# A change to a kernel

A Trainium2 kernel in raw Bass. Each change is traced through the code before it is run; then its result is given, and at the end why.

## The inputs

From the reference program:

~~~python
kernel_name = 'mk_recurrent_d1_jaxref_r4_85f685'
_drawn_inputs = setup_inputs
def setup_inputs(seed: int=0):
    np.random.seed(seed)
    _w = jnp.asarray
    def _L0_attn_setup():
        import jax, jax.numpy as jnp
        import numpy as np
        B, S, D, H = (2, 512, 512, 16)
        HD = D // H
        NEG = jnp.float32(-1000000000.0)
        key = jax.random.key(seed)
        ks = jax.random.split(key, 6)
        slopes = np.array([2 ** (-8.0 * (i + 1) / H) for i in range(H)], dtype=np.float32)
        return {'hidden_states': jax.random.normal(ks[0], (B, S, D), jnp.float32), 'qkv_w': jax.random.normal(ks[1], (3 * D, D), jnp.float32) * (1.0 / np.sqrt(D)), 'qkv_b': jax.random.normal(ks[2], (3 * D,), jnp.float32) * 0.01, 'out_w': jax.random.normal(ks[3], (D, D), jnp.float32) * (1.0 / np.sqrt(D)), 'out_b': jax.random.normal(ks[4], (D,), jnp.float32) * 0.01, 'alibi_slopes': jnp.asarray(slopes)}
    _L0_attn_in = _L0_attn_setup()
    def _L0_ffn_setup():
        import jax, jax.numpy as jnp
        import numpy as np
        B, S, H, E, K, I = (2, 256, 512, 32, 8, 192)
        key = jax.random.key(seed)
        ks = jax.random.split(key, 5)
        scaled = lambda k, shp, fan: jax.random.normal(k, shp, jnp.float32) * fan ** (-0.5)
        return {'hidden_states': jax.random.normal(ks[0], (B, S, H), jnp.float32), 'router_w': scaled(ks[1], (E, H), H), 'w_gate': scaled(ks[2], (E, H, I), H), 'w_up': scaled(ks[3], (E, H, I), H), 'w_down': scaled(ks[4], (E, I, H), I)}
    _L0_ffn_in = _L0_ffn_setup()
    _d = {'L0_attn_hidden_states': _L0_attn_in['hidden_states'], 'L0_attn_qkv_w': _L0_attn_in['qkv_w'], 'L0_attn_qkv_b': _L0_attn_in['qkv_b'], 'L0_attn_out_w': _L0_attn_in['out_w'], 'L0_attn_out_b': _L0_attn_in['out_b'], 'L0_attn_alibi_slopes': _L0_attn_in['alibi_slopes'], 'L0_ffn_router_w': _L0_ffn_in['router_w'], 'L0_ffn_w_gate': _L0_ffn_in['w_gate'], 'L0_ffn_w_up': _L0_ffn_in['w_up'], 'L0_ffn_w_down': _L0_ffn_in['w_down']}
    _x0 = _d['L0_attn_hidden_states']
    _d['L0_attn_hidden_states'] = jax.random.normal(jax.random.fold_in(jax.random.key(seed), 1), (2, 1024, 512), dtype=_x0.dtype)
    del _x0
    return _d
def setup_inputs(seed=0):
    import zlib
    import numpy as np
    out = dict(_drawn_inputs(seed))
    spreads = {}
    factors = {'L0_attn_qkv_b': 40.9, 'L0_attn_out_b': 44.5}
    for name, (base, spread) in spreads.items():
        noise = np.random.default_rng([zlib.crc32(name.encode()), seed]).standard_normal(out[name].shape)
        drawn = base * np.exp(spread * noise) if base else spread * noise
        out[name] = jnp.asarray(drawn.astype(out[name].dtype))
    for name, factor in factors.items():
        out[name] = (out[name] * factor).astype(out[name].dtype)
    return out
~~~

## The kernel

This version passes the check below. Parts that the changes do not touch are left out, as marked.

~~~python
from contextlib import ExitStack
import concourse.bass as bass
from concourse import mybir
ALU = mybir.AluOpType
ACT = mybir.ActivationFunctionType
AX_X = mybir.AxisListType.X
F32 = mybir.dt.float32
F16 = mybir.dt.float16
I32 = mybir.dt.int32
U32 = mybir.dt.uint32
SX = 16.0
SW = 64.0
UNSCALE = 1.0 / (SX * SW)
SROUTE = 4096.0
def attention_times_moe_kernel(nc, x, qkv_w, qkv_b, out_w, out_b, slopes, router_w, w_gate, w_up, w_down, out):
    B, S, D = x.shape
    H = slopes.shape[0]
    HD = D // H
    E, _, I = w_gate.shape
    P = 128
    T = B * S
    NT = T // P
    C = D // P
    QT = S // P
    RQ = 3 * D // P
    RO = D // P
    NTOK = 512
    TG = T // NTOK
    SUB = NTOK // P
# ... lines 30 to 36 stand in the diff
    NW = C * 2 * 2 * I + 4 * D
    WSLOTS = 3
    WD = C * 2 * 2 * I
    assert IB == 64 and TG == 4 and C == 4 and QT == 8 and B == 2
    x_t = x.rearrange("b (t p) d -> p (b t) d", p=P)
    out_t = out.rearrange("b (t p) d -> p (b t) d", p=P)
    qkvw_t = qkv_w.rearrange("(r p) d -> p r d", p=P)
    outw_t = out_w.rearrange("(r p) d -> p r d", p=P)
    qk_dram = nc.dram_tensor("qk_parts", [2, 2 * D, T], F16, kind="Internal").ap()
    o_dram = nc.dram_tensor("o_sums", [D, T], F32, kind="Internal").ap()
    den_dram = nc.dram_tensor("o_dens", [H, T], F32, kind="Internal").ap()
    rden_dram = nc.dram_tensor("o_rdens", [H, T], F32, kind="Internal").ap()
    x_tab = nc.dram_tensor("x_parts", [T, 2 * D], F16, kind="Internal").ap()
    w_tab = nc.dram_tensor("w_parts", [E, P, NW], F16, kind="Internal").ap()
    y_tab = nc.dram_tensor("y_slots", [NB * P, D], F32, kind="Internal").ap()
    with ExitStack() as ctx:
        def sb(name, shape, dt=F32):
            return ctx.enter_context(nc.sbuf_tensor(name, shape, dt))
        def sem(name):
            return ctx.enter_context(nc.semaphore(name))
        bank = ctx.enter_context(nc.psum_tensor("bank", [P, 8, 512], F32))
        ident = sb("ident", [P, P])
        wT = [sb(f"wT{i}", [P, C, RQ + RO, P], F16) for i in range(2)]
        rT = [sb(f"rT{i}", [P, C, E], F16) for i in range(2)]
        xT_all = sb("xT_all", [P, 2, C, NT, P], F16)
        xT = [xT_all[:, i, :, :, :] for i in range(2)]
        wbuf = xT_all[:, :, :, :, :].rearrange("p i c t q -> p (i c t q)")
        wraw = wbuf[:, 0:8192].bitcast(F32)
        wg_raw, wu_raw = (wraw[:, i * C * I:(i + 1) * C * I].rearrange("p (c i) -> p c i", c=C) for i in range(2))
        wda_raw, wdb_raw = (wraw[:, 2 * C * I + i * D:2 * C * I + (i + 1) * D] for i in range(2))
# ... lines 67 to 83 left out
        scratch = sb("scratch", [P, SCRATCH])
# ... lines 85 to 89 left out
        mn = sb("mn", [P, QT])
        NR = H * T // P
        rden = sb("rden", [P, NR])
        ident16 = sb("ident16", [P, P], F16)
        identh = sb("identh", [P, P], F16)
        later = sb("later", [P, P], F16)
        q_off = sb("q_off", [P, QT, QT])
        k_bias4 = sb("k_bias4", [P, 4])
        k_bias = sb("k_bias", [P, H])
        rows_f = sb("rows_f", [P, QT, QT])
        rows16 = sb("rows16", [P, QT, QT, 3], F16)
# ... lines 101 to 108 left out
        def carve(at, shape, dt=F32):
            n = 1
            for d in shape[1:]:
                n *= d
            words = n if dt == F32 else n // 2
            v = scratch[:, at:at + words]
            if dt != F32:
                v = v.bitcast(dt)
            if len(shape) == 3:
                v = v.rearrange("p (a b) -> p a b", a=shape[1])
            return v, at + words
        at = 0
        wst, xn, qk_f, qk_p = [], [], [], [[], []]
        for i in range(4):
            v, at = carve(at, [P, D]); wst.append(v)
        for i in range(2):
            v, at = carve(at, [P, D]); xn.append(v)
        for i in range(4):
            v, at = carve(at, [P, NTOK]); qk_f.append(v)
        for j in range(2):
            for i in range(4):
                v, at = carve(at, [P, NTOK], F16); qk_p[j].append(v)
        rl, at = carve(at, [P, NT, E])
        rr, at = carve(at, [P, NT, E])
        x16 = []
        for i in range(2):
            v, at = carve(at, [P, 2, D], F16); x16.append(v)
        below, at = carve(at, [P, E, E])
        iota3, at = carve(at, [P, 3, NB])
        thr, at = carve(at, [P, NT])
        tok_id, at = carve(at, [P, NT])
# ... lines 140 to 146 stand in the diff
            n = 1
            for d in shape[1:]:
                n *= d
            words = n if dt != F16 else n // 2
            v = xfree[:, at:at + words]
            if dt != F32:
                v = v.bitcast(dt)
            if len(shape) == 3:
                v = v.rearrange("p (a b) -> p a b", a=shape[1])
            return v, at + words
        mask16, at = carve_x(at, [P, NT, E], F16)
        carry, at = carve_x(at, [P, NT + 1, E])
        val, at = carve_x(at, [P, NT, E])
        over, at = carve_x(at, [P, E, NT])
        nblk, at = carve_x(at, [P, E])
        first, at = carve_x(at, [P, E])
        base, at = carve_x(at, [P, E])
        s8f, at = carve_x(at, [P, NT, K])
        w8, at = carve_x(at, [P, NT, K])
        blk_i, at = carve_x(at, [P, NT * K], I32)
        low_i, at = carve_x(at, [P, NT * K], I32)
        blk_f, at = carve_x(at, [P, NT * K])
        low_f, at = carve_x(at, [P, NT * K])
        tab_f, at = carve_x(at, [P, NB])
        payload, at = carve_x(at, [P, NT * K, 3], F16)
        rhs, oh = [], []
        for i in range(2):
            v, at = carve_x(at, [P, 4, 3 * NB], F16); rhs.append(v)
            v, at = carve_x(at, [P, 4, P], F16); oh.append(v)
        assert at <= NT * D
        eq = v_flat[:, 0:NT * K * E].rearrange("p (t k e) -> p t k e", t=NT, k=K)
        cmp_e = v_flat[0:1, 0:NB * (E - 1)].rearrange("p (b e) -> p b e", b=NB)
        at = 0
        qs, ks, pr, alibi = [], [], [], []
        for i in range(2):
            v, at = carve(at, [P, S], F16); qs.append(v)
            v, at = carve(at, [P, S], F16); ks.append(v)
        for i in range(2):
            qs.append(wbuf[:, (5 + i) * S:(6 + i) * S])
            ks.append(wbuf[:, 8192 + (5 + i) * S:8192 + (6 + i) * S])
        assert S >= 2 * (2 * C * I + 2 * D) // 5 and 5 * S >= NW
        tb, at = carve(at, [P, S])
        for i in range(2):
# ... lines 190 to 202 stand in the diff
            v, at = carve(at, [P, 2 * D], F16); xg.append(v)
        for i in range(2):
            v, at = carve(at, [P, 2 * C, P], F16); xb.append(v)
            v, at = carve(at, [P, D]); ysb.append(v)
            v, at = carve(at, [P, 3, P], F16); h16.append(v)
            v, at = carve(at, [P, 3, P], F16); hT.append(v)
        tA, at = carve(at, [P, I])
        h_f, at = carve(at, [P, I])
        rb = []
        assert at <= SCRATCH - 2 * D, at
        at = SCRATCH - 2 * D
        for i in range(2):
            v, at = carve(at, [P, C, P]); rb.append(v)
        at = 0
        ya = []
        oT, on, xr, th, ga, fin = [], [], [], [], [], []
        for i in range(2):
            v, at = carve(at, [P, C, P], F16)
            w, at = carve(at, [P, C, P], F16); oT.append([v, w])
            v, at = carve(at, [P, C, P]); on.append(v)
            v, at = carve(at, [P, D]); ya.append(v)
            v, at = carve(at, [P, D]); xr.append(v)
            v, at = carve(at, [P, D]); th.append(v)
            v, at = carve(at, [P, D]); ga.append(v)
            v, at = carve(at, [P, D]); fin.append(v)
        const_ld = [sem(f"const_ld{i}") for i in range(6)]
        x_ld = [sem(f"x_ld{i}") for i in range(4)]
        wst_ld = [sem(f"wst_ld{i}") for i in range(4)]
        ident_ok = sem("ident_ok")
        tp_full = sem("tp_full")
# ... lines 233 to 236 left out
        rstd_ok = sem("rstd_ok")
# ... lines 238 to 241 left out
        qkf_free = sem("qkf_free")
        qk_hi = sem("qk_hi")
        qk_st = [sem(f"qk_st{i}") for i in range(4)]
# ... lines 245 to 247 left out
        consts_ok = sem("consts_ok")
        kb_ok = sem("kb_ok")
        dch = sem("dch")
        pch = sem("pch")
        kch = sem("kch")
        qk_in = [sem(f"qk_in{i}") for i in range(4)]
        slope_rel = sem("slope_rel")
        alibi_ok = sem("alibi_ok")
# ... lines 256 to 287 left out
        v_free = sem("v_free")
# ... lines 289 to 322 left out
        NPROJ = 8 * TG
        HEADS = B * H
        PAIR = [(hh, b) for hh in range(2) for b in range(B)]
        NL = len(PAIR)
        AUG = 3 * HD
        KR = AUG + 3 * QT
        @block.sync
        def _(sp):
            for s in range(TG):
                sp.sem_inc(qk_st[s], 16)
# ... lines 333 to 337 left out
            for i in range(4):
                sp.dma_start(o_all[:, 4 * i:4 * i + 4, :], x_t[:, 4 * i:4 * i + 4, :]).then_inc(x_ld[i], 16)
            sp.dma_start(qk_bias[:, :], qkv_b[0:2 * D].rearrange("(r p) -> p r", p=P),
                         allow_slow_non_contiguous=True).then_inc(const_ld[0], 16)
            sp.dma_start(v_bias[:, :], qkv_b[2 * D:3 * D].partition_broadcast(P)).then_inc(const_ld[1], 16)
            sp.dma_start(o_bias[:, :], out_b.partition_broadcast(P)).then_inc(const_ld[2], 16)
            sp.dma_start(slope[:, :], slopes.partition_broadcast(P)).then_inc(const_ld[3], 16)
            sp.dma_start(rwst[:, :], router_w).then_inc(const_ld[4], 16)
            for s in range(4):
                sp.dma_start(wst[s], qkvw_t[:, s, :]).then_inc(wst_ld[s], 16)
            with sp.Fori(0, RQ // 4 - 1) as g:
                for s in range(4):
                    sp.wait_ge(tp_full, g * 4 + (s + 1))
                    sp.dma_start(wst[s], qkvw_t[:, bass.ds(g * 4 + (s + 4), 1), :].rearrange("p r d -> p (r d)"))\
                        .then_inc(wst_ld[s], 16)
            for s in range(RO):
                sp.wait_ge(tp_full, RQ + s - 3)
                sp.dma_start(wst[s], outw_t[:, s, :]).then_inc(wst_ld[s], 16)
            with sp.Fori(0, NT // 2) as g:
                for s in range(2):
                    sp.wait_ge(x_lo_ok, g * 2 + (s + 3))
                    sp.dma_start(x_tab[bass.ds((g * 2 + s) * P, P), :], x16[s].rearrange("p j d -> p (j d)"))\
                        .then_inc(x16_st[s], 16)
            for s in range(2):
                sp.wait_ge(x16_st[s], NT // 2 * 16 + 16)
            with sp.Fori(0, 8) as r:
                for s in range(TG):
                    sp.wait_ge(qkf_free, r * 4 + (s + 5))
                    for j in range(2):
                        sp.dma_start(qk_dram[j, bass.ds(r * P, P), s * NTOK:(s + 1) * NTOK],
# ... lines 368 to 374 stand in the diff
                for k, j in enumerate((0, 0, 1)):
                    sp.dma_start(qs[l][HD * k:HD * (k + 1), :],
                                 qk_dram[j, bass.ds(row, HD), tok]).then_inc(qk_in[l], 16)
                for k, j in enumerate((0, 1, 0)):
                    sp.dma_start(ks[l][HD * k:HD * (k + 1), :],
                                 qk_dram[j, bass.ds(row + D, HD), tok]).then_inc(qk_in[l], 16)
            def store_head(h, b):
                tok = slice(b * S, (b + 1) * S)
                sp.wait_ge(o_out, h * 2 + (b + 2))
                sp.dma_start(o_dram[bass.ds(h * HD, HD), tok], o_sb[b][0:HD, :]).then_inc(o_st[b], 16)
                sp.dma_start(den_dram[bass.ds(h, 1), tok], o_sb[b][HD:HD + 1, :]).then_inc(o_st[b], 16)
            def load_weights(e):
                sp.dma_start(wg_raw, w_gate[bass.ds(e, 1), :, :].rearrange("e (c p) i -> p (e c) i", p=P))\
                    .then_inc(wraw_ld, 16)
                sp.dma_start(wu_raw, w_up[bass.ds(e, 1), :, :].rearrange("e (c p) i -> p (e c) i", p=P))\
                    .then_inc(wraw_ld, 16)
                sp.dma_start(wda_raw, w_down[bass.ds(e, 1), 0:IA, :].rearrange("e p d -> p (e d)"))\
                    .then_inc(wraw_ld, 16)
                for k in range(2):
                    sp.dma_start(wdb_raw[IB * k:IB * (k + 1), :],
                                 w_down[bass.ds(e, 1), IA:I, :].rearrange("e p d -> p (e d)"))\
                        .then_inc(wraw_ld, 16)
            def store_weights(e):
                sp.wait_ge(w16_lo, e + 1)
                sp.dma_start(w_tab[bass.ds(e, 1), :, :].rearrange("e p f -> p (e f)"), w16).then_inc(w_st, 16)
            def four_heads(g, tail):
                for l, (hh, b) in enumerate(PAIR):
                    if not tail:
                        sp.wait_ge(st_full, g * (NL * QT) + (l + 1) * QT)
                        load_head(g + 1, l)
                    store_weights(g * NL + l)
                    if not (tail and l == NL - 1):
# ... lines 407 to 416 stand in the diff
            four_heads(H // 2 - 1, True)
            for b in range(B):
                sp.wait_ge(o_st[b], 32 * H + 32)
            sp.dma_start(o_T, o_dram.rearrange("(c p) t -> p c t", p=P)).then_inc(ot_ld, 16)
            sp.dma_start(rden[:, :], den_dram.rearrange("h (a k) -> (h a) k", k=NR)).then_inc(den_ld, 16)
            sp.wait_ge(o_out, HEADS + 1)
            sp.wait_ge(w_st, E * 16 + 16)
            def load_slot(g, s):
                e = g * WSLOTS + s
                free_at = sp.value_load(slot_wait[0:1, bass.ds(e, 1)], min_val=1, max_val=NB + 2)
                sp.wait_ge(y_full, free_at)
                sp.sem_inc(sp_seen, 1)
                sp.dma_start(wslot[:, s, :], w_tab[bass.ds(e, 1), :, :].rearrange("e p f -> p (e f)"))\
                    .then_inc(w_ld, 16)
                sp.wait_ge(w_ld, g * (16 * WSLOTS) + (16 * s + 16))
                sp.sem_inc(sp_seen, 1)
            with sp.Fori(0, E // WSLOTS) as g:
                for s in range(WSLOTS):
                    load_slot(g, s)
            for s in range(E % WSLOTS):
                load_slot(E // WSLOTS, s)
            sp.wait_ge(rden_ok, 1)
            sp.dma_start(rden_dram.rearrange("h (a k) -> (h a) k", k=NR), rden[:, :]).then_inc(rden_st, 16)
            sp.wait_ge(rden_st, 16)
            def load_rden(g):
                for s in range(2):
                    sp.wait_ge(on_ok, g * 2 + (s + 1))
                    for q in range(P // HD):
                        rows = rden_dram.rearrange("(c q) t -> q c t", c=C)[q:q + 1, :, bass.ds((g * 2 + s) * P, P)]\
                            .broadcast_to([HD, C, P])
# ... lines 447 to 449 left out
            def output_dma(g, tail):
# ... lines 451 to 453 left out
                if not tail:
# ... lines 455 to 464 left out
        def _(pe):
# ... lines 466 to 485 left out
            pe.wait_ge(const_ld[4], 16)
# ... lines 487 to 517 left out
            for s in range(TG):
                qk_tile(0, s)
            pe.wait_ge(pch, 4)
# ... lines 521 to 525 left out
            with pe.Fori(0, 3) as r:
                for s in range(TG):
                    qk_tile(r + 1, s)
            with pe.Fori(0, 4) as r:
                for s in range(TG):
                    qk_tile(r + 4, s)
                    list_step(r * 4 + s, s % 2)
            pe.wait_ge(proj_free, NPROJ + 4)
            with pe.Fori(0, NT // 4) as g:
                for s in range(4):
                    pe.wait_ge(v_free, g * 4 + (s + 1))
# ... lines 537 to 544 left out
            pe.wait_ge(v_free, NT + 4)
            def scores(n, g, l, k):
                i = QT - 1 - k
                if k == 0:
                    pe.wait_ge(qk_in[l], g * 96 + 96)
                pe.wait_ge(s_free, n * QT + (k if k > QT // 2 else k + 1))
# ... lines 551 to 553 left out
                for a in range(0, keys, 512):
                    w = min(512, keys - a)
                    ins = pe.matmul(bank[:, a // 512 if k < QT // 2 else k % 2, 0:w], qs[l][0:AUG, i * P:(i + 1) * P],
                                    ks[l][0:AUG, a:a + w], start=True, stop=True)
                ins.then_inc(s_full, 1)
            def shift_rows(n):
                pe.wait_ge(rows_ok, n + 1)
                t = bank[:, 0, :].bitcast(F16)
                for i in range(QT):
                    ins = pe.transpose(t[0:3 * QT, i * P:(i + 1) * P],
                                       rows16[:, i, :, :].rearrange("p j r -> p (j r)"), identh[:, :])
                ins.then_inc(rows_t, 1)
            def scores_t(n, l, j):
                if j == 0:
                    pe.wait_ge(rows_in, n + 2)
                pe.wait_ge(p_ok, n * QT + (j + 1))
                queries = S - j * P
                for a in range(0, queries, 512):
                    w = min(512, queries - a)
                    ins = pe.matmul(bank[:, 2 + 2 * (j % 2) + a // 512, 0:w], ks[l][0:KR, j * P:(j + 1) * P],
                                    qs[l][0:KR, j * P + a:j * P + a + w], start=True, stop=a > 0)
                    if a == 0:
                        ins = pe.matmul(bank[:, 2 + 2 * (j % 2), 0:P], ident16[:, :], later[:, :],
                                        start=False, stop=True)
                ins.then_inc(st_full, 1)
            def values(n, l, j):
                pe.wait_ge(p_ok, n * QT + (j + 3))
                if j == 0:
                    pe.wait_ge(v_ok, n + 1)
                    pe.wait_ge(o_out, n + 1)
                for half in range(2):
                    a, z = max(j * P, half * 512), (half + 1) * 512
                    if a < z:
                        ins = pe.matmul(bank[0:HD + 1, 6 + half, a - half * 512:512], v_cur[l % 2][:, j, :],
                                        pr[j % 2][:, a - j * P:z - j * P], start=(j == 0),
                                        stop=(j == 4 * half + 3))
                ins.then_inc(pv_done, 1)
            def four_heads(g, tail):
                for l, (hh, b) in enumerate(PAIR):
                    n = g * NL + l
                    more = not (tail and l == NL - 1)
                    g1, l1 = g + (l + 1) // NL, (l + 1) % NL
                    for j in range(QT):
                        if more and 0 < 2 * j <= QT:
                            scores(n + 1, g1, l1, 2 * j - 1)
                        if more and j == 0:
                            scores(n + 1, g1, l1, 0)
                        if more and j == 6:
                            shift_rows(n + 1)
                        scores_t(n, l, j)
                        if more and 0 < 2 * j < QT:
                            scores(n + 1, g1, l1, 2 * j)
# ... lines 606 to 612 stand in the diff
            with pe.Fori(0, H // 2 - 1) as g:
                four_heads(g, False)
            four_heads(H // 2 - 1, True)
            pe.wait_ge(o_out, HEADS + 1)
            def turn_block(g4, q):
                s = q % 2
                pe.wait_ge(xg_ld[q], g4 * 16 + 16)
                pe.wait_ge(xb_ok, g4 * 4 + (q + 1))
                t = bank[:, s, :].bitcast(F16).rearrange("p (c q) -> p c q", c=2 * C)
                for c in range(2 * C):
                    ins = pe.transpose(t[:, c, :], xg[q][:, c * P:(c + 1) * P], identh[:, :])
                ins.then_inc(tp2, 1)
            def gate_up(b, s, e):
                pe.wait_ge(w_ld, e * 16 + 16)
                pe.wait_ge(xb_ok, b + 3)
                pe.wait_ge(hf_ok, b + 1)
                for c in range(C):
                    ins = three(bank[:, 2 + s, 0:2 * I], lambda i: xb[s][:, i * C + c, :],
                                lambda j: wslot[:, bass.ds(e % WSLOTS, 1), (c * 2 + j) * 2 * I:(c * 2 + j + 1) * 2 * I]
                                .rearrange("p s q -> p (s q)"), c == 0, c == C - 1)
                ins.then_inc(gu_ok, 1)
            def turn_hidden(b, s):
                pe.wait_ge(h_lo, b + 1)
                pe.wait_ge(ht_ok, b + 1)
                t = bank[:, 6 + s, :].bitcast(F16).rearrange("p (c q) -> p c q", q=P)
                for m in range(3):
                    ins = pe.transpose(t[:, m, :], h16[s][:, m, :], identh[:, :])
                ins.then_inc(t2, 1)
            def down(b, s, e):
                def wd(a, j, rows):
                    at_ = WD + (a * 2 + j) * D
                    return wslot[0:rows, bass.ds(e % WSLOTS, 1), at_:at_ + D].rearrange("p s d -> p (s d)")
                pe.wait_ge(ht_ok, b + 3)
                pe.wait_ge(y_ok, b + 1)
                y = bank[:, 4 + s, :]
                three(y, lambda i: hT[s][:, i, :], lambda j: wd(0, j, P), True, False)
                pe.matmul(y, hT[s][:, 2, :], wd(1, 0, P), start=False, stop=False)
                pe.matmul(y, hT[s][0:IB, 2, :], wd(1, 1, IB), start=False, stop=True).then_inc(y_full, 1)
# ... lines 651 to 666 stand in the diff
            turn_block(0, 0)
            turn_block(0, 1)
            gate_up(0, 0, expert(0))
            turn_block(0, 2)
            gate_up(1, 1, expert(1))
            turn_hidden(0, 0)
            with pe.Fori(0, NB // 4 - 1) as g:
                four_blocks(g, False)
            four_blocks(NB // 4 - 1, True)
            pe.wait_ge(y_ok, NB + 2)
            with pe.Fori(0, NT // 2) as g:
                for s in range(2):
                    pe.wait_ge(ot_lo, g * 2 + (s + 3))
                    pe.wait_ge(fin_ok, g * 2 + 2)
                    for c in range(C):
                        ins = three(bank[:, 2 + s, :], lambda i: oT[s][i][:, c, :],
                                    lambda j: wT[j][:, c, 12:16, :].rearrange("p r q -> p (r q)"),
                                    c == 0, c == C - 1)
                    ins.then_inc(s_out, 1)
        @block.scalar
        def _(act):
            act.sem_inc(rows_in, 1)
            act.sem_inc(p_ok, 2)
            act.sem_inc(xb_ok, 2)
            act.wait_ge(var_ok, 1)
            act.activation(small[:, 0, :], small[:, 1, :], ACT.Sqrt, scale=1.0 / (SX * SX)).then_inc(std_ok, 1)
            def bank4(n):
                return bank[:, n, :].rearrange("p (c q) -> p c q", c=C)
            with act.Fori(0, (RQ + RO) // 4) as g:
                for s in range(4):
# ... lines 697 to 708 left out
            act.wait_ge(rstd_ok, 2)
            act.activation(rl, rr, ACT.Exp).then_inc(ev_act, 1)
            with act.Fori(0, 8) as r:
                for s in range(TG):
                    act.wait_ge(proj_full, r * 4 + (s + 1))
                    act.sem_inc(maxima_seen, 1)
                    act.wait_ge(qkf_free, r * 4 + (s + 1))
# ... lines 716 to 719 left out
                    act.wait_ge(qk_st[s], r * 32 + 16)
                    act.activation(qk_p[0][s], qk_f[s], ACT.Copy).then_inc(qk_hi, 1)
            def head_bias(h, hh):
                act.activation(alibi[hh], rel, ACT.Copy, scale=slope[:, bass.ds(h, 1)]).then_inc(slope_rel, 1)
            def rows_under_q(n, l):
                act.wait_ge(rows_t, n + 2)
                act.activation(qs[l][AUG:KR, :], bank[0:3 * QT, 0, :].bitcast(F16), ACT.Copy).then_inc(rows_in, 1)
            def lay_values(h, l):
                b = PAIR[l][1]
                act.activation(v_cur[l % 2], v_sb[:, b * QT:(b + 1) * QT, bass.ds(h, 1), :]
                               .rearrange("p j h d -> p j (h d)"), ACT.Copy).then_inc(v_ok, 1)
            def split_hi(e, k):
                if k == 0:
                    act.wait_ge(wraw_ld, e * 80 + 80)
                    act.sem_inc(maxima_seen, 1)
                    act.wait_ge(w_st, e * 16 + 16)
                    act.sem_inc(maxima_seen, 1)
                to, raw = ((w16_gu[:, :, 0, 0:I], wg_raw), (w16_gu[:, :, 0, I:2 * I], wu_raw),
                           (w16_d[:, 0, 0, :], wda_raw), (w16_d[:, 1, 0, :], wdb_raw))[k]
                act.activation(to, raw, ACT.Copy, scale=SW).then_inc(w16_hi, 1)
            def softmax(n, l, j):
                act.wait_ge(st_full, n * QT + (j + 1))
                act.wait_ge(pv_done, n * QT + (j + 1))
                act.activation(pr[j % 2][:, 0:S - j * P],
                               bank[:, 2 + 2 * (j % 2):4 + 2 * (j % 2), :].rearrange("p a k -> p (a k)")[:, 0:S - j * P],
                               ACT.Exp, scale=1.0 / SS, bias=k_bias4[:, l:l + 1]).then_inc(p_ok, 1)
            def four_heads(g, tail):
                for l, (hh, b) in enumerate(PAIR):
                    n = g * NL + l
                    if b == 1 and not tail:
                        act.wait_ge(s_free, n * QT + (QT + 1))
                        act.sem_inc(maxima_seen, 1)
                        head_bias(g * 2 + (hh + 2), hh)
                    for j in range(QT):
                        if j == 6 and not (tail and l == NL - 1):
                            rows_under_q(n + 1, (l + 1) % NL)
                        softmax(n, l, j)
                        if 3 <= j < 7:
                            split_hi(n, j - 3)
                        if j == 3 and not (tail and l == NL - 1):
# ... lines 760 to 765 stand in the diff
            lay_values(0, 0)
            rows_under_q(0, 0)
            with act.Fori(0, H // 2 - 1) as g:
                four_heads(g, False)
            four_heads(H // 2 - 1, True)
            def take_block(b, s):
                act.wait_ge(tp2, b + 3)
                act.wait_ge(gu_ok, b + 1)
                act.activation(xb[s].rearrange("p c q -> p (c q)"), bank[:, s, :].bitcast(F16), ACT.Copy).then_inc(xb_ok, 1)
            def tanh_gate(b, s):
                act.wait_ge(gu_ok, b + 3)
                act.wait_ge(hf_ok, b + 2)
                act.activation(tA, bank[:, 2 + s, 0:I], ACT.Tanh, scale=0.5 * UNSCALE).then_inc(tanh_ok, 1)
            def hidden_hi(b, s):
                act.wait_ge(hf_ok, b + 3)
                act.wait_ge(t2, b + 1)
                act.activation(h16[s][:, 0, :], h_f[:, 0:IA], ACT.Copy)
                act.activation(h16[s][:, 2, 0:IB], h_f[:, IA:I], ACT.Copy).then_inc(h_hi, 1)
            def step(b, s, blocks, hiddens):
                if blocks:
                    take_block(b + 3, 1 - s)
                if hiddens:
                    tanh_gate(b + 2, s)
                    hidden_hi(b + 2, s)
            act.wait_ge(o_out, HEADS + 1)
            take_block(0, 0)
            take_block(1, 1)
            tanh_gate(0, 0)
            hidden_hi(0, 0)
            take_block(2, 0)
# ... lines 796 to 812 left out
        def _(dve):
# ... lines 814 to 817 left out
            dve.sem_inc(v_free, 4)
# ... lines 819 to 841 left out
            dve.wait_ge(const_ld[3], 16)
            dve.tensor_copy(slope1[:, :], slope[:, :])
            dve.tensor_scalar(slope[:, :], slope[:, :], SS, None, ALU.mult).then_inc(rstd_ok, 1)
            dve.wait_ge(kb_ok, 1)
            dve.wait_ge(rstd_ok, 1)
# ... lines 847 to 849 left out
            dve.wait_ge(const_ld[0], 16)
# ... lines 851 to 887 left out
            dve.tensor_tensor(rr, rl, small[:, 2, :].unsqueeze(2).broadcast_to([P, NT, E]), ALU.subtract)\
                .then_inc(rstd_ok, 1)
# ... lines 890 to 921 left out
            dve.wait_ge(pch, 4)
# ... lines 923 to 928 left out
            dve.tensor_scalar(base, first, float(P), 1.0, ALU.mult, ALU.add).then_inc(rt, 1)
            dve.wait_ge(rt, R + 7)
            dve.tensor_tensor(val, val, base.unsqueeze(1).broadcast_to([P, NT, E]), ALU.add).then_inc(rt, 1)
# ... lines 932 to 984 left out
            dve.wait_ge(const_ld[1], 16)
            with dve.Fori(0, NT // 4) as g:
                for s in range(4):
                    list_step(g * 4 + (NT + s), s % 2)
                    dve.wait_ge(pq, g * 4 + (s + 1))
                    dve.scalar_tensor_tensor(
# ... lines 991 to 993 left out
                        op0=ALU.mult, op1=ALU.add).then_inc(v_free, 1)
# ... lines 995 to 999 left out
            dve.scalar_tensor_tensor(out=slot_w[:, :], in0=bank[:, 7, NB:2 * NB], scalar=UNSCALE / SROUTE,
                                     in1=slot_wl[:, :], op0=ALU.mult, op1=ALU.add).then_inc(rstd_ok, 1)
            def row_max(n, k, hh):
                i = QT - 1 - k
                keys = (i + 1) * P
                if k == 0:
                    dve.wait_ge(alibi_ok, n[1] + 2)
                dve.wait_ge(s_full, n[0] * QT + (k + 1))
                dve.sem_inc(scores_seen, 1)
                s_ = bank[:, 0:2, :].rearrange("p a k -> p (a k)") if k < QT // 2 else bank[:, k % 2, :]
                at_ = 0 if k < QT // 2 else k % 2 * 512
                dve.tensor_tensor_reduce(tb[:, at_:at_ + keys], s_[:, 0:keys],
                                         alibi[hh][:, S - keys:S], -1.0 / SS, 3.0e38, ALU.add, ALU.min,
                                         mn[:, i:i + 1]).then_inc(s_free, 1)
            def make_rows(n, h, l):
                dve.wait_ge(s_free, n * QT + (QT + 1))
                dve.wait_ge(rows_t, n + 1)
                dve.tensor_scalar(k_bias4[:, l:l + 1], k_bias[:, bass.ds(h, 1)], 1.0, None, ALU.mult)
                dve.scalar_tensor_tensor(out=rows_f[:, :, :], in0=q_off[:, :, :], scalar=slope1[:, bass.ds(h, 1)],
                                         in1=mn[:, :].unsqueeze(2).broadcast_to([P, QT, QT]),
# ... lines 1020 to 1038 left out
            def take_output(n, h, b):
                dve.wait_ge(pv_done, n * QT + (QT + 2))
# ... lines 1041 to 1043 left out
            def four_heads(g, tail):
                for l, (hh, b) in enumerate(PAIR):
                    n = g * NL + l
                    if not (tail and l == NL - 1):
                        nh = g * 2 + (hh + b)
                        for k in range(1, QT):
                            row_max((n + 1, nh), k, PAIR[(l + 1) % NL][0])
                        make_rows(n + 1, nh, (l + 1) % NL)
                    split_lo(n)
                    if not (tail and l >= NL - 2):
                        row_max((n + 2, g * 2 + (l + 2) // 2), 0, PAIR[(l + 2) % NL][0])
                    take_output(n, g * 2 + hh, b)
            dve.wait_ge(kb_ok, 2)
            for k in range(QT):
# ... lines 1058 to 1074 left out
            def take_hidden(b, s):
                dve.wait_ge(t2, b + 3)
                dve.wait_ge(y_full, b + 1)
                dve.tensor_copy(hT[s].rearrange("p m q -> p (m q)"), bank[:, 6 + s, :].bitcast(F16)[:, 0:3 * P])\
# ... lines 1079 to 1085 left out
            def block_pair(g, tail=False, first_pair=False):
                for s in range(2):
                    if not tail:
                        hidden(g * 2 + (s + 2), s)
                    if not (tail and s == 1):
                        take_hidden(g * 2 + (s + 1), 1 - s)
                    if not tail:
# ... lines 1093 to 1104 left out
            block_pair(NB // 2 - 1, tail=True)
            dve.wait_ge(const_ld[2], 16)
# ... lines 1107 to 1137 left out
        def _(pool):
            pool.sem_inc(qkf_free, 4)
            pool.sem_inc(x_lo_ok, 2)
            pool.memset(ident[:, :], 0.0).then_inc(pch, 1)
            pool.wait_ge(pch, 1)
            pool.affine_select(out=ident[:, :], in_=ident[:, :], compare_op=ALU.not_equal, fill=1.0,
                               base=0, pattern=[[-1, P]], channel_multiplier=1).then_inc(ident_ok, 1)
            pool.memset(ident16[:, :], 0.0)
            pool.memset(identh[:, :], 0.0)
            pool.memset(later[:, :], 0.0).then_inc(pch, 1)
            pool.iota(q_off[:, :, :], pattern=[[-P, QT], [P, QT]], base=0, channel_multiplier=-1,
                      allow_small_or_imprecise_dtypes=True)
            pool.iota(k_bias[:, :], pattern=[[0, H]], base=0, channel_multiplier=1,
                      allow_small_or_imprecise_dtypes=True).then_inc(kb_ok, 1)
            pool.wait_ge(pch, 2)
            pool.affine_select(out=ident16[:, :], in_=ident16[:, :], compare_op=ALU.not_equal, fill=SS,
                               base=0, pattern=[[-1, P]], channel_multiplier=1)
            pool.affine_select(out=identh[:, :], in_=identh[:, :], compare_op=ALU.not_equal, fill=1.0,
                               base=0, pattern=[[-1, P]], channel_multiplier=1)
            pool.affine_select(out=later[:, :], in_=later[:, :], compare_op=ALU.is_ge, fill=-60000.0,
                               base=0, pattern=[[1, P]], channel_multiplier=-1).then_inc(pch, 1)
            pool.wait_ge(pch, 3)
            pool.memset(below, 1.0)
            pool.memset(zero16, 0.0)
            pool.memset(ones16, 1.0)
            pool.memset(tri16, 1.0).then_inc(kch, 1)
            pool.iota(iota3, pattern=[[0, 3], [1, NB]], base=0, channel_multiplier=0, allow_small_or_imprecise_dtypes=True)
            pool.iota(thr, pattern=[[P, NT]], base=0, channel_multiplier=0, allow_small_or_imprecise_dtypes=True)
            pool.iota(tok_id, pattern=[[P, NT]], base=0, channel_multiplier=1, allow_small_or_imprecise_dtypes=True)
            pool.wait_ge(kch, 1)
            pool.affine_select(out=below, in_=below, compare_op=ALU.is_gt, fill=0.0, base=0,
# ... lines 1169 to 1174 stand in the diff
                    pool.tensor_tensor(x16[s][:, 1, :], xn[s], x16[s][:, 0, :], ALU.subtract).then_inc(x_lo_ok, 1)
            def qk_lo(r, s):
                pool.wait_ge(qk_hi, r * 4 + (s + 1))
                pool.tensor_tensor(qk_p[1][s], qk_f[s], qk_p[0][s], ALU.subtract).then_inc(qkf_free, 1)
            with pool.Fori(0, 8) as r:
                for s in range(TG):
                    qk_lo(r, s)
# ... lines 1182 to 1207 stand in the diff
                    pool.wait_ge(slope_rel, g * 2 + (hh + 1))
                    pool.sem_inc(slope_seen, 1)
                    pool.affine_select(out=alibi[hh], in_=alibi[hh], compare_op=ALU.is_ge, fill=no_key,
                                       base=S - P, pattern=[[-1, S]], channel_multiplier=1).then_inc(alibi_ok, 1)
            def gather(g4, q):
                if g4 is not FIRST:
                    pool.wait_ge(tp2, g4 * 4 + (q - 1))
                    pool.sem_inc(pl_seen, 1)
                b = q if g4 is FIRST else g4 * 4 + q
                pool.tensor_copy(idx1[q][:, :], tok_idx[:, bass.ds(b, 1)]).then_inc(ix_ok, 1)
                pool.wait_ge(ix_ok, b + 1)
                pool.sem_inc(pl_seen, 1)
                pool.indirect_dma_start(xg[q], None, x_tab,
                                        bass.IndirectOffsetOnAxis(ap=idx1[q][:, :].bitcast(U32), axis=0))\
                    .then_inc(xg_ld[q], 16)
            def store(b, s):
                pool.wait_ge(y_ok, b + 3)
                pool.sem_inc(pl_seen, 1)
                pool.dma_start(y_tab[bass.ds(b * P, P), :], ysb[s]).then_inc(y_st[s], 16)
            FIRST = None
            def four_blocks(g, gathers):
                for q in range(4):
                    if q < gathers:
                        gather(g + (q + 7) // 4, (q + 7) % 4)
                    store(g * 4 + q, q % 2)
            pool.wait_ge(o_out, HEADS + 1)
            for q in range(4):
                gather(FIRST, q)
            for q in range(3):
                gather(1, q)
# ... lines 1238 to 1260 left out
def kernel(**inputs):
# ... lines 1262 to 1267 left out
    for name in _INS:
        a = _np.ascontiguousarray(inputs[name])
        arrays[f"in_{name}_dram"] = a
        args.append(nc.dram_tensor(f"in_{name}_dram", a.shape, _mybir.dt.from_np(a.dtype), kind="ExternalInput").ap())
    for i, (shape, dtype) in enumerate(_OUTS):
        dt = _mybir.dt.from_np(_np.dtype(dtype))
        args.append(nc.dram_tensor(f"out_{i}_dram", shape, dt, kind="ExternalOutput").ap())
# ... lines 1275 to 1278 left out
~~~

## The check

Each version is built for the chip and then run in the instruction-level simulator with its race detector on. The run must end, and the outputs must be finite and agree with the reference within bounds. A version can fail by a data race, a semaphore race, a deadlock, NaN or inf, wrong values, a read of memory that it has not written, or a refusal by the build. The simulator fills memory that was never written with NaN and refuses most reads of bytes that still belong to an earlier tile. The race detector takes semaphore waits and drains, with what follows from them, as order. Queue order serves between TensorE's matmuls and transposes, except in the row-tile case below; on another engine it does not order a compute instruction's write after an earlier compute instruction's read, whatever the distance. It also counts as data races, when nothing orders them, two engines on one PSUM bank and 32-partition quadrant, reads included; two matmuls from different row tiles of one tiling mode into one bank and quadrant; and two Pool instructions in which different Q7 cores both read or both write the same 16 partitions, the cores being counted from each operand's start partition. A wait on an engine's compute instruction covers its earlier compute instructions. Most reads of SBUF or PSUM bytes last written under another tensor's name are refused, padding included.

## Change 1, to the kernel above

~~~diff
--- before.py
+++ after.py
@@ -30,7 +30,7 @@
     IA, IB = P, I - P
     EPS = 1e-5
     SS = SX * SX
-    SCRATCH = 12320
+    SCRATCH = 12800
     K = 8
     NB = T * K // P + E
     assert NB % 4 == 0 and NB * 3 <= 512
@@ -140,7 +140,9 @@
         zero16, at = carve(at, [P, 512], F16)
         tri16, at = carve(at, [P, P], F16)
         ones16, at = carve(at, [P, P], F16)
-        assert at <= SCRATCH, at
+        assert at <= SCRATCH - S - S // 2, at
+        rel, at = carve(SCRATCH - S - S // 2, [P, S])
+        k_rows, at = carve(at, [P, S], F16)
         xfree = o_all[:, :, :].rearrange("p t d -> p (t d)")
         at = 0
         def carve_x(at, shape, dt=F32):
@@ -190,13 +192,12 @@
             v, at = carve(at, [P, S]); pr.append(v)
         for i in range(2):
             v, at = carve(at, [P, S]); alibi.append(v)
-        rel, at = carve(at, [P, S])
         o_sb, v_cur = [], []
         for i in range(2):
             v, at = carve(at, [P, S]); o_sb.append(v)
         for i in range(2):
             v, at = carve(at, [P, QT, HD + 1]); v_cur.append(v)
-        assert at <= SCRATCH, at
+        assert at <= SCRATCH - S - S // 2, at
         at = 0
         xg, xb, ysb, h16, hT = [], [], [], [], []
         for i in range(4):
@@ -368,7 +369,9 @@
                                      qk_p[j][s]).then_inc(qk_st[s], 16)
             for s in range(TG):
                 sp.wait_ge(qk_st[s], 8 * 2 * 16 + 16)
-            sp.wait_ge(alibi_ok, 1)
+            sp.wait_ge(rstd_ok, 3)
+            sp.wait_ge(v_free, NT + 4)
+            sp.wait_ge(kch, 4)
             def load_head(g, l):
                 row, b = (g * 2 + PAIR[l][0]) * HD, PAIR[l][1]
                 tok = slice(b * S, (b + 1) * S)
@@ -407,10 +410,10 @@
                         load_weights(g * NL + (l + 1))
                     store_head(g * 2 + hh, b)
             load_head(0, 0)
-            load_head(0, 1)
-            sp.wait_ge(v_free, NT + 4)
-            load_head(0, 2)
-            load_head(0, 3)
+            for l in range(NL):
+                sp.dma_start(ks[l][AUG:KR, :], k_rows[AUG:KR, :]).then_inc(consts_ok, 16)
+            for l in range(1, NL):
+                load_head(0, l)
             load_weights(0)
             with sp.Fori(0, H // 2 - 1) as g:
                 four_heads(g, False)
@@ -606,7 +609,7 @@
                         if j:
                             values(n, l, j - 1)
                     values(n, l, QT - 1)
-            pe.wait_ge(consts_ok, 1)
+            pe.wait_ge(consts_ok, 16 * NL)
             for k in range(QT):
                 scores(0, 0, 0, k)
             shift_rows(0)
@@ -651,16 +654,19 @@
             def expert(b):
                 return pe.value_load(expert_of[0:1, bass.ds(b, 1)], min_val=0, max_val=E - 1)
             def four_blocks(g, tail):
-                e = [expert(g * 4 + q) for q in range(2)]
+                e = {}
                 for q in range(4):
                     b = g * 4 + q
+                    if q < 2 or not tail:
+                        e[q + 2] = expert(b + 2)
                     if q == 0:
                         turn_block(g, 3)
                     elif not tail:
                         turn_block(g + 1, q - 1)
                     if q < 2 or not tail:
-                        e.append(expert(b + 2))
                         gate_up(b + 2, q % 2, e[q + 2])
+                    if q < 2:
+                        e[q] = expert(b)
                     if q < 3 or not tail:
                         turn_hidden(b + 1, (q + 1) % 2)
                     down(b, q % 2, e[q])
@@ -760,6 +766,7 @@
                             lay_values(g * 2 + (hh + b), (l + 1) % NL)
             act.wait_ge(kb_ok, 2)
             act.wait_ge(alibi_ok, 1)
+            act.wait_ge(rstd_ok, 3)
             for hh in range(2):
                 head_bias(hh, hh)
             act.wait_ge(v_free, NT + 4)
@@ -1169,6 +1176,20 @@
                                pattern=[[1, E], [-1, E]], channel_multiplier=0)
             pool.affine_select(out=tri16, in_=tri16, compare_op=ALU.is_gt, fill=0.0, base=0,
                                pattern=[[1, P]], channel_multiplier=-1).then_inc(pch, 1)
+            kr = k_rows[AUG:KR, :]
+            kv = kr.rearrange("p (j k) -> p j k", j=QT)
+            pool.wait_ge(pch, 4)
+            pool.memset(kr, SS).then_inc(kch, 1)
+            pool.wait_ge(kch, 2)
+            pool.affine_select(out=kv, in_=kv, compare_op=ALU.is_ge, fill=0.0, base=0,
+                               pattern=[[-3, QT], [0, P]], channel_multiplier=1).then_inc(kch, 1)
+            pool.wait_ge(kch, 3)
+            pool.affine_select(out=kv, in_=kv, compare_op=ALU.is_ge, fill=0.0, base=2,
+                               pattern=[[3, QT], [0, P]], channel_multiplier=-1).then_inc(kch, 1)
+            pool.wait_ge(kch, 4)
+            pool.iota(rel, pattern=[[1, S]], base=P - S, channel_multiplier=-1,
+                      allow_small_or_imprecise_dtypes=True).then_inc(alibi_ok, 1)
+            pool.wait_ge(alibi_ok, 1)
             with pool.Fori(0, NT // 2) as g:
                 for s in range(2):
                     pool.wait_ge(x_hi, g * 2 + (s + 1))
@@ -1182,26 +1203,6 @@
             pool.wait_ge(go_list, 1)
             pool.memset(v_sb[:, :, :, HD:HD + 1], 1.0).then_inc(pch, 1)
             pool.wait_ge(pch, 5)
-            pool.wait_ge(v_free, NT + 4)
-            pool.wait_ge(rstd_ok, 3)
-            for s in range(TG):
-                pool.wait_ge(qk_st[s], 8 * 2 * 16 + 16)
-            for b in range(NL):
-                r = ks[b][AUG:KR, :]
-                v = r.rearrange("p (j k) -> p j k", j=QT)
-                pool.memset(r, SS).then_inc(kch, 1)
-                pool.wait_ge(kch, 3 * b + 2)
-                pool.affine_select(out=v, in_=v, compare_op=ALU.is_ge, fill=0.0, base=0,
-                                   pattern=[[-3, QT], [0, P]], channel_multiplier=1).then_inc(kch, 1)
-                pool.wait_ge(kch, 3 * b + 3)
-                pool.affine_select(out=v, in_=v, compare_op=ALU.is_ge, fill=0.0, base=2,
-                                   pattern=[[3, QT], [0, P]], channel_multiplier=-1).then_inc(kch, 1)
-            pool.wait_ge(kch, 3 * NL + 1)
-            pool.sem_inc(consts_ok, 1)
-            pool.iota(rel, pattern=[[1, S]], base=P - S, channel_multiplier=-1,
-                      allow_small_or_imprecise_dtypes=True).then_inc(alibi_ok, 1)
-            pool.wait_ge(alibi_ok, 1)
-            pool.wait_ge(const_ld[3], 16)
             no_key = pool.to_reg(-1.0e9 * SS)
             with pool.Fori(0, H // 2) as g:
                 for hh in range(2):
~~~

### Trace

1. Hunks in order.
 - SCRATCH goes from 12320 to 12800 words.
 - `rel` and a new `k_rows` take the last 1536 words of scratch.
 - The phase-two carve drops `rel`, so `o_sb` and `v_cur` slide down.
 - SP: `alibi_ok` wait replaced by `rstd_ok` 3, `v_free` 20, `kch` 4.
 - SP: four DMAs copy `k_rows[96:120]` into `ks[l]`, each adding 16 to `consts_ok`.
 - PE: `consts_ok` wait becomes 64; `expert` loads are reordered.
 - Act: gains `wait_ge(rstd_ok, 3)` before `head_bias`.
 - Pool: builds `k_rows` and `rel` early. It loses the late `ks` build and its waits on `v_free`, `rstd_ok`, `qk_st[s]` and `const_ld[3]`.

2. Phase-one scratch, in words: wst 0–2048, xn –3072, qk_f –5120, qk_p[0] 5120–6144, qk_p[1] 6144–7168, rl –7680, rr –8192, x16 –9216, below –10240. With NB = 160, iota3 ends at 10720, thr and tok_id at 10752, zero16 at 11008, tri16 at 11072 and ones16 at 11136. The assert needs at most 12800 − 1536 = 11264, which holds. `rel` is 11264–12288 and `k_rows` 12288–12800, so neither meets a phase-one buffer.

3. Phase two: qs/ks 0–2048, tb –3072, pr –5120, alibi 5120–7168, o_sb –9216, v_cur –9744. The assert holds. Phase three's `rb` is 11776–12800, over `rel` and `k_rows`. It is filled only after `rden_ok`, at the end of the heads, long after the last `head_bias`. SBUF grows by 480 × 4 = 1920 bytes per partition; other allocations are in left-out lines, so the total cannot be formed.

4. Are the `k_rows` bytes good? Pool's `kch` goes 1 (tri16 memset), 2 (`memset(kr, SS)`), 3, 4, with a wait between each in-place pair. AUG = 96 and KR = 120, so the operands start at partition 96 and cover 24. The patterns are those formerly applied to `ks[b][AUG:KR, :]`. SP waits `kch` 4, the last increment, before its DMAs. The bytes are written under the `scratch` name and copied as such.

5. Are the `ks` destinations free? ks[0] and ks[1] lie over wst; ks[2] and ks[3] lie in `wbuf`, which is xT_all. SP has waited `v_free` NT + 4 = 20, meaning every V tile is consumed, so the PE reads of xT_all are done. `load_head` writes rows 0–96, while the new DMAs write 96–120. They are disjoint. PE waits `consts_ok` 64 = 16 × 4, the full sum, so no partial count suffices.

6. `expert` order. Non-tail: q=0 sets e[2] and e[0]; q=1 sets e[3] and e[1]; q=2 sets e[4] and uses e[2]; q=3 sets e[5] and uses e[3]. Tail: q=0 and q=1 set the same four, and q=2, 3 use e[2], e[3]. No missing key.

7. `rel` and `alibi_ok`. Pool's iota raises it to 1 early and Act waits 1. Later increments come only after `slope_rel`, which Act itself raises, so value 1 comes from the iota alone. The slope value is safe without Pool's `const_ld[3]`: DVE waits for it, scales it and raises `rstd_ok`, on which Act waits.

8. New placements. `v_cur` lies over `below`; Act writes it after `v_free` 20, once DVE's list work is past. `o_sb[0]` is over rl/rr, and DVE writes it at `take_output`, after all routing. `o_sb[1]` is over x16, whose stores SP awaited (`x16_st`) before the qk stores and so before any head load. These close through `qk_in` and the scores chain.

9. Which job did Pool's removed `qk_st[s]` waits do? The old Pool waited `qk_st[s]` at 8·2·16 + 16 = 272, then raised `alibi_ok`; Act's `wait_ge(alibi_ok, 1)` therefore stood behind the last qk stores. By steps 2 and 3, `alibi[0]` is exactly qk_p[0][0..3] and `alibi[1]` exactly qk_p[1][0..3], which those DMAs read. Now `alibi_ok` 1 comes before Pool's x loop and gives nothing.

10. Does anything else hold Act back? Its own loop waits `qk_st[s]` at r·32 + 16. At r=0 that is 16 (SP's seed), at r=4 it is 144, at r=7 it is 240. Value 240 covers the stores of rounds 0–6. The round-7 stores take it from 240 to 272, and no printed Act line waits for 272.

11. Does `rstd_ok` 3 carry it? From the printed increments, 1 is the slope scaling, 2 the `rr` subtraction and 3 the `slot_w` write on DVE. That follows the V loop, which waits `pq` and list steps from PE. PE enters V after `proj_free` NPROJ + 4, which speaks of PSUM tiles evacuated into qk_f, not of DMA completion. Pool's part after `qk_lo(7, s)` is `qkf_free`, on which SP *issues* the stores. Pool then does the v_sb memset and `pch` 5 with no `qk_st` wait.

12. Could SP forward the order? SP waits `qk_st[s]` at 272, then `rstd_ok` 3, `v_free` and `kch`, and only then starts `load_head`. Its first signals after 272 are `qk_in` and `consts_ok`. Act's first `head_bias` comes before even its own `v_free` wait and uses neither. The Trainium skill's DMA page says the ordering available to an author is the completion semaphore's full increment; issue of the store is not completion. Lines 995–999 and others of DVE are left out and are not guessed at.

13. Consequence: `act.activation(alibi[0], rel, ...)` writes words 5120–6144 while round 7's DMA from `qk_p[0][s]` is unordered with it. The same holds for `alibi[1]` against `qk_p[1][s]`, and for Pool's `affine_select` on them. In time the V phase probably gives the stores room, so values would likely be right, but the detector asks for order rather than time.

14. Weighing: the layout, the constant rows, the semaphore counts and the expert order hold. The write of `alibi` over qk_p against the last qk stores has lost its only visible ordering. Deadlock is not indicated: `rstd_ok` 3 and `v_free` 20 do not depend on what waits for them. The forecast is a data race, with a left-out wait on 272 or an SBUF shortage as the remaining doubts.

Verdict before the run: it fails with a data race (chance of passing: 13 in 100).

### Result

The version failed with a data race.

~~~text
RaceCondition: Single-core race (core 0)
WRITE(scratch) without proper synchronization with prior op READ(scratch) that updates qk_st0 to 256, but this WRITE only waited on qk_st0 >= 240. The prior op is SDMA packets on HWDGE queue of SP (qSPDynamicHW) engines 0,1,2,3,4,5,6,7,8,9,10,11,12,13,14,15 (#97 on engine 0).
Prior Instruction I-180 :  SP DMACopy out=[dt.float16@qk_parts_set:R[SP_tmp_178][[2048, 128], [1, 512]], R64[SP_bcreg1_lo:SP_bcreg1_hi]] in=[dt.float16@scratch_set+10240:[[25600, 128], [1, 512]], R64[SP_bcreg1_lo:SP_bcreg1_hi]] queue=qSPDynamicHW mode=Copy oob_is_err=True cce_op=AluOpType.bypass single_packet=False ant_dge_precooked=True  update:S[qk_st0]+=16
Current Instruction I-3817 : ACT Activation wait:S[rstd_ok]>=3 out=[dt.float32@scratch_set+5120:[[12800, 128], [1, 1024]]] in=[dt.float32@scratch_set+11264:[[12800, 128], [1, 1024]], 0, dt.float32@slope_set:[[16, 128], [1, 1]], 0] func=ActivationFunctionType.Copy  update:S[slope_rel]++1
~~~

## Trying a fix

Steps 9 to 13 found it: I-180 is round 7's store from qk_p[0][0], raising qk_st0 to 256; I-3817 is `head_bias` into alibi[0], holding only 240. Act needs 272 on every `qk_st[s]`. The early `alibi_ok` likewise drops Pool's ones column before `lay_values`; `pch` 5 restores it.

~~~diff
--- before.py
+++ after.py
@@ -768,4 +768,7 @@
             act.wait_ge(alibi_ok, 1)
             act.wait_ge(rstd_ok, 3)
+            for s in range(TG):
+                act.wait_ge(qk_st[s], 8 * 2 * 16 + 16)
+            act.wait_ge(pch, 5)
             for hh in range(2):
                 head_bias(hh, hh)
~~~

The seed of 16 plus eight rounds of two stores makes 272, so both `alibi` buffers are written after every read of qk_p. Pool's `v_sb` memset is the fifth `pch`, so `lay_values` follows it. The old `alibi_ok` implied both waits, so a new deadlock is unlikely, and no space is added. The moved `o_sb` and `v_cur`, with users in left-out lines, leave the main doubt. Chance of passing: 85 in 100.

The patched version passed the check.

The run confirms that 272 on every `qk_st[s]`, together with `pch` 5, passes; the patched version was not run on a chip. It cures the fault and keeps the early `rel` and `k_rows`. The cause states the loss before `lay_values` as fact, but left-out lines may order it; no run tested `pch` 5 alone. That wait could stand just before `lay_values(0, 0)`, leaving `head_bias` free of it.

## Why change 1 failed

A compute engine may overwrite a buffer only when its write is ordered after the completion of every DMA that reads the old bytes; the Trainium skill's DMA page gives completion as the order available. Before the change, Pool's 272 waits preceded its `alibi_ok`, which carried them to Act. A chip has the same unordered overwrite of a store's source, though the V phase between them may hide it (not run).

The trace in hindsight. The forecast of a data race was right, for the right cause; steps 9, 10 and 11 decided it and hold. The result settles step 14's doubts: the build found space, and no left-out wait supplied 272.

The trace missed at least one possible loss. The old `alibi_ok` also followed `pch` 5, Pool's memset of the ones column in `v_sb`, which `lay_values` reads. No printed Act line replaced it; left-out lines may order it, and no run tested it apart.

To carry over. When a semaphore increment is moved earlier on its engine, list every wait and write that used to precede it. For each consumer of that semaphore, check that buffers it overwrites are still ordered after every earlier read of them, which for a compute engine's write after a DMA's read means the DMA's completion, not its issue, and that data it reads is still ordered after its writer.
